# A change to a kernel

A Trainium2 kernel in Tile for eight cores. Each change is traced through the code before it is run; then its result is given, and at the end why.

## The inputs

From the reference program:

~~~python
kernel_name = 'mk_conv_attn_hybrid_d2_conv_nchw512_r2_a7524b'
~~~

The reference program's inputs, by name, type and shape, before any split over the cores:

~~~text
x: bfloat16 [2, 256, 32, 32]
L0_conv_norm_w: bfloat16 [256]
L0_conv_norm_b: bfloat16 [256]
L0_conv_wq: bfloat16 [256, 256]
L0_conv_bq: bfloat16 [256]
L0_conv_wk: bfloat16 [256, 256]
L0_conv_bk: bfloat16 [256]
L0_conv_wv: bfloat16 [256, 256]
L0_conv_bv: bfloat16 [256]
L0_conv_wp: bfloat16 [256, 256]
L0_conv_bp: bfloat16 [256]
L1_attn_Wq: bfloat16 [256, 256]
L1_attn_bq: bfloat16 [256]
L1_attn_Wk: bfloat16 [256, 256]
L1_attn_bk: bfloat16 [256]
L1_attn_Wv: bfloat16 [256, 256]
L1_attn_bv: bfloat16 [256]
L1_attn_Wo: bfloat16 [256, 256]
L1_attn_bo: bfloat16 [256]
L1_ffn_Wg: bfloat16 [256, 8]
L1_ffn_bg: bfloat16 [8]
L1_ffn_W1: bfloat16 [8, 256, 384]
L1_ffn_b1: bfloat16 [8, 384]
L1_ffn_W2: bfloat16 [8, 384, 256]
L1_ffn_b2: bfloat16 [8, 256]
~~~

## The kernel

This version passes the check below.

~~~python
import math
import ml_dtypes
import numpy as np
from concourse import bass, mybir
from concourse.libnrt import PhysicalAddress, get_dma_mask_from_physical, logical_to_physical_core_id
N, C, P = 1024, 256, 128
AF = mybir.ActivationFunctionType
ALU = mybir.AluOpType
AX = mybir.AxisListType
F32, BF, HF = mybir.dt.float32, mybir.dt.bfloat16, mybir.dt.float16
NB = ml_dtypes.bfloat16
GROUPS = [list(range(8))]
def input_shard_spec():
    return {"x": ("core_a", None, None, None)}
def _freqs():
    g = np.arange(256)
    even = 2 * g
    even[0] = 512
    odd = 2 * g + 1
    return [even, odd]
def _tables():
    fr = _freqs()
    t = np.arange(512).reshape(4, P)
    fwd = np.zeros((P, 2, 2, 4, 256))
    for par in range(2):
        ang = 2 * np.pi * ((t[:, :, None] * fr[par][None, None, :]) % N) / N
        fwd[:, par, 0] = np.cos(ang).transpose(1, 0, 2)
        fwd[:, par, 1] = np.sin(ang).transpose(1, 0, 2)
    fwd[:, 0, 1, :, 0] = 0.0
    f = np.stack([fr[j // 2][(j % 2) * P : (j % 2 + 1) * P] for j in range(4)], 1)
    w = np.where(f == 512, 1.0, 2.0) / 32.0
    blk = np.arange(9)
    a = 2 * np.pi * ((f[:, :, None] * blk) % 8) / 8
    ca, sa = np.cos(a) * w[:, :, None], np.sin(a) * w[:, :, None]
    t1 = np.stack([ca, -sa], 1)
    t2 = np.stack([-sa, -ca], 1)
    tw = np.stack([t1, t2], 1)
    tw = np.repeat(tw[:, :, :, :, None, :], 2, axis=4)
    r = np.arange(P)
    ang = 2 * np.pi * ((f[:, :, None] * r) % N) / N
    inv = np.stack([np.cos(ang), np.sin(ang)], 1)
    return fwd, tw, inv
def kernel(tc, ins, outs):
    nc = tc.nc
    out = outs[0]
    V, S, G, T, SY = nc.vector, nc.scalar, nc.gpsimd, nc.tensor, nc.sync
    ET = mybir.EngineType
    fwd_np, tw_np, inv_np = _tables()
    gn_np = np.kron(np.eye(16), np.ones((8, 8)) / 8.0)
    sel_np = np.kron(np.eye(2), np.ones((9, 9)))
    msk_np = np.tile(np.eye(9)[:, 0:8], (2, 1))[:, :, None] * sel_np[:, None, :]
    gn_d = nc.inline_tensor(np.concatenate([gn_np, gn_np / 2], 1).astype(np.float32), name="c_gn")
    tk_d = nc.inline_tensor(np.concatenate([msk_np.reshape(18, 144), np.kron(np.eye(2), np.eye(9)[:, 0:1])], 1).astype(np.float32), name="c_tk")
    ident_d = nc.inline_tensor(np.concatenate([np.eye(P), np.eye(P)[::-1]], 1).astype(np.float16), name="c_ident")
    identb_d = nc.inline_tensor(np.eye(P).astype(NB), name="c_identb")
    fwd_d = nc.inline_tensor(fwd_np.astype(np.float16), name="c_fwd")
    ti_np = np.concatenate([tw_np.reshape(P, -1), inv_np.reshape(P, -1)], 1)
    TW = tw_np.reshape(P, -1).shape[1]
    ti_d = nc.inline_tensor(ti_np.astype(np.float16), name="c_ti")
    wbuf = nc.dram_tensor("wbuf", [8, 18, P], HF)
    cwd = nc.dram_tensor("cwd", [4, 256], HF)
    from contextlib import ExitStack
    with ExitStack() as es:
        sb = es.enter_context(tc.sbuf_pool(name="sb", bufs=1))
        wk = es.enter_context(tc.sbuf_pool(name="wk", bufs=2))
        psT = es.enter_context(tc.psum_pool(name="psT", bufs=2))
        psA = es.enter_context(tc.psum_pool(name="psA", bufs=4))
        psB = es.enter_context(tc.psum_pool(name="psB", bufs=2))
        es.enter_context(tc.manual_schedule(engines={ET.PE, ET.Activation, ET.DVE, ET.SP}))
        _n = [0]
        def tile(shape, dt=HF, name=None):
            _n[0] += 1
            return sb.tile(shape, dt, name=name or f"t{_n[0]}")
        def pa(shape, dt=F32):
            _n[0] += 1
            return psA.tile(shape, dt, name=f"pa{_n[0]}", tag="a")
        def pb(shape, dt=F32):
            _n[0] += 1
            return psB.tile(shape, dt, name=f"pb{_n[0]}", tag="b")
        def mm(o, l, r, st, sp):
            T.matmul(o, l, r, start=st, stop=sp, skip_group_check=True)
        def cp(eng, o, i):
            if eng is S:
                S.copy(o, i)
            else:
                eng.tensor_copy(o, i)
        def collective(dst, src, **kw):
            with tc.collective(replica_groups=GROUPS, shared_outs=[dst], sems=1) as cc:
                (recv,) = cc.sems
                inc = cc.remote_dma_broadcast_einops(dst, src, remote_sem=recv, **kw)
                cc.wait_inc(recv, inc, acquire=[dst])
        nhalf = tile([P, 2], F32, name="nhalf")
        G.memset(nhalf[:], -0.5)
        eps = tile([P, 1], F32, name="eps")
        G.memset(eps[:], 1e-5)
        nident = tile([P, P], name="nident")
        zeros = tile([P, 512], name="zeros")
        V.memset(zeros[:], 0.0)
        vpid = V.partition_id()
        def warm(n, pool=None):
            if n:
                d = (pool or pb)([P, 512])
                for _ in range(n):
                    mm(d[:], zeros[:, 0:P], zeros[:], True, True)
        x_d = ins["x"][0].rearrange("(t p) h w -> p t (h w)", p=P)
        x_sb = tile([P, 2, N], BF, name="x_sb")
        x_loc = tile([P, 2, 256], BF, name="x_loc")
        ident2 = tile([P, 2 * P], name="ident2")
        ident, flip = ident2[:, 0:P], ident2[:, P : 2 * P]
        identb = tile([P, P], BF, name="identb")
        gnt = tile([P, 2 * P], F32, name="gnt")
        rowsA = tile([4, P], BF, name="rowsA")
        rowsC = tile([4, P], BF, name="rowsC")
        rowsB = tile([26, P], BF, name="rowsB")
        dume = tile([P, 1], F32, name="dume")
        xp = lambda t, h: dict(out=x_sb[:, t, h * 512 : h * 512 + 512], in_=x_d[:, t, h * 512 : h * 512 + 512])
        SY.dma_start(**xp(0, 0))
        S.dma_start(**xp(1, 0))
        SY.dma_start(**xp(0, 1))
        SY.dma_start(**xp(1, 1))
        S.activation(dume[:], zeros[:, 0:1], AF.Exp)
        gpid = G.partition_id()
        def rows(dst, names):
            for k, nm in enumerate(names):
                G.dma_start(out=dst[2 * k : 2 * k + 2, :], in_=ins[nm].rearrange("(t p) -> t p", p=P))
        rows(rowsA, ["L0_conv_norm_w", "L0_conv_norm_b"])
        G.dma_start(out=x_loc[:], in_=x_d[:, :, bass.ds((gpid % 4) * 256, 256)])
        rows(rowsC, ["L0_conv_bq", "L0_conv_bv"])
        G.dma_start(out=rowsB[0:2, :], in_=ins["L1_attn_bv"].rearrange("(t p) -> t p", p=P))
        G.dma_start(out=rowsB[2:26, :], in_=ins["L1_ffn_b1"].rearrange("x (t p) -> (x t) p", p=P))
        SY.dma_start(out=identb[:], in_=identb_d[:, :])
        SY.dma_start(out=gnt[:], in_=gn_d[:, :])
        def w2(name, eng):
            t = tile([P, 2, 256], BF, name="w_" + name)
            eng.dma_start(out=t[:], in_=ins[name].rearrange("(t p) c -> p t c", p=P))
            return t
        wk0 = w2("L0_conv_wk", SY)
        wq0 = w2("L0_conv_wq", SY)
        wp0 = w2("L0_conv_wp", SY)
        wv0 = w2("L0_conv_wv", SY)
        SY.dma_start(out=ident2[:], in_=ident_d[:, :])
        bpb = tile([P, 256], BF, name="bpb")
        bob = tile([P, 256], BF, name="bob")
        bgb = tile([P, 8], BF, name="bgb")
        b2_sb = tile([8, 256], BF, name="b2_sb")
        wg = tile([P, 2, 8], BF, name="wg")
        tkt = tile([18, 146], F32, name="tkt")
        SY.dma_start(out=bpb[:], in_=ins["L0_conv_bp"][:].unsqueeze(0).to_broadcast([P, 256]))
        wq1 = w2("L1_attn_Wq", SY)
        wk1 = w2("L1_attn_Wk", SY)
        wv1 = w2("L1_attn_Wv", SY)
        wo1 = w2("L1_attn_Wo", SY)
        SY.dma_start(out=bob[:], in_=ins["L1_attn_bo"][:].unsqueeze(0).to_broadcast([P, 256]))
        fwd = tile([P, 2, 2, 4, 256], name="fwd")
        for par in range(2):
            SY.dma_start(out=fwd[:, par], in_=fwd_d[:, par])
        ti = tile([P, ti_np.shape[1]], name="ti")
        SY.dma_start(out=ti[:], in_=ti_d[:, :])
        SY.dma_start(out=tkt[:], in_=tk_d[:, :])
        SY.dma_start(out=wg[:], in_=ins["L1_ffn_Wg"].rearrange("(t p) x -> p t x", p=P))
        SY.dma_start(out=bgb[:], in_=ins["L1_ffn_bg"][:].unsqueeze(0).to_broadcast([P, 8]))
        SY.dma_start(out=b2_sb[:], in_=ins["L1_ffn_b2"][:, :])
        w1 = [tile([P, 2, 384], BF, name=f"w1_{x}") for x in range(8)]
        w2_ = [tile([P, 3, 256], BF, name=f"w2_{x}") for x in range(8)]
        def stream(xs):
            for x in xs:
                SY.dma_start(out=w1[x][:], in_=ins["L1_ffn_W1"][x].rearrange("(t p) h -> p t h", p=P))
                SY.dma_start(out=w2_[x][:], in_=ins["L1_ffn_W2"][x].rearrange("(t p) e -> p t e", p=P))
        stream(range(2))
        twt = ti[:, 0:TW].rearrange("p (z ri j b k) -> p z ri j b k", z=2, ri=2, j=4, b=2)
        inv = ti[:, TW:].rearrange("p (ri j r) -> p ri j r", ri=2, j=4)
        st6 = tile([P, 3, 6], F32, name="st6")
        mv = tile([P, 2, 2], F32, name="mv")
        av = tile([P, 2], F32, name="av")
        junk = tile([P, 512], name="junk")
        S.activation(junk[:], x_sb[:, 1, 0:512], AF.Identity, scale=1.0 / 512, accum_out=av[:, 0:1])
        S.activation(junk[:], x_sb[:, 1, 0:512], AF.Square, scale=512**-0.5, accum_out=av[:, 1:2])
        V.bn_stats(st6[:, 0, :], x_sb[:, 0, 0:512])
        V.bn_stats(st6[:, 1, :], x_sb[:, 0, 512:])
        V.bn_stats(st6[:, 2, :], x_sb[:, 1, 512:])
        V.bn_aggr(mv[:, 0, :], st6[:, 0:2, :].rearrange("p a b -> p (a b)"))
        V.bn_aggr(mv[:, 1, :], st6[:, 2, :])
        for t in range(2):
            V.scalar_tensor_tensor(mv[:, t, 1:2], mv[:, t, 0:1], mv[:, t, 0:1], mv[:, t, 1:2], ALU.mult, ALU.add)
        def transp(srct, dst_fn, eng):
            for m in range(2):
                tp = pb([P, 256], BF)
                for k in range(2):
                    T.transpose(tp[:, k * P : k * P + P], srct[:, k, m * P : m * P + P], identb[:])
                dst_fn(m, tp, eng)
        warm(8, pa)
        gps = pb([P, 2, 2])
        mm(gps[:, 1, :], gnt[:, P : 2 * P], av[:], True, False)
        for t in range(2):
            mm(gps[:, t, :], gnt[:, t * P : t * P + P], mv[:, t, :], False, t == 1)
        gm2 = tile([P, 2], F32, name="gm2")
        gvar = tile([P, 2], F32, name="gvar")
        gmn = tile([P, 2], F32, name="gmn")
        V.tensor_copy(gmn[:], gps[:, :, 0])
        V.tensor_tensor(gm2[:], gmn[:], gmn[:], ALU.mult)
        V.scalar_tensor_tensor(gvar[:], gps[:, :, 1], 1e-6, gm2[:], ALU.add, ALU.subtract)
        grs = tile([P, 2], F32, name="grs")
        G.tensor_tensor(grs[:], gvar[:], nhalf[:], ALU.pow)
        colp = pb([P, 4], BF)
        T.transpose(colp[:], rowsA[:], identb[0:4, 0:4])
        cols = tile([P, 4], F32, name="cols")
        S.copy(cols[:], colp[:])
        nmw = tile([P, 2], F32, name="nmw")
        V.scalar_tensor_tensor(nmw[:], gmn[:], -1.0, cols[:, 0:2], ALU.mult, ALU.mult)
        warm(1, pa)
        atp = pa([P, 2, 256])
        for m in range(2):
            for k in range(2):
                mm(atp[:, m, :], wk0[:, k, m * P : m * P + P], wq0[:, k, :], k == 0, k == 1)
        at = tile([P, 2, 256], name="at")
        S.activation(at[:], atp[:], AF.Copy, scale=1.0 / 16)
        wpT = tile([P, 2, 256], name="wpT")
        transp(wp0, lambda m, tp, e: cp(e, wpT[:, m, :], tp[:]), S)
        warm(2, pa)
        colpC = pb([P, 4], BF)
        T.transpose(colpC[:], rowsC[:], identb[0:4, 0:4])
        colsb = tile([P, 4], BF, name="colsb")
        S.copy(colsb[:], colpC[:])
        dp = pb([P, 2])
        for m in range(2):
            for k in range(2):
                mm(dp[:, m : m + 1], wk0[:, k, m * P : m * P + P], colsb[:, k : k + 1], k == 0, k == 1)
        dcol = tile([P, 2], name="dcol")
        S.activation(dcol[:], dp[:], AF.Copy, scale=1.0 / 16)
        pvp = pa([P, 2, 256])
        for m in range(2):
            for k in range(2):
                mm(pvp[:, m, :], wv0[:, k, m * P : m * P + P], wpT[:, k, :], k == 0, k == 1)
        pvT = tile([P, 2, 256], name="pvT")
        vrb = tile([P, 256], name="vrb")
        S.activation(nident[:], ident, AF.Copy, scale=-1.0 / 256)
        ga = tile([P, 2], F32, name="ga")
        gb = tile([P, 2], F32, name="gb")
        V.tensor_tensor(ga[:], grs[:], cols[:, 0:2], ALU.mult)
        for t in range(2):
            V.scalar_tensor_tensor(gb[:, t : t + 1], nmw[:, t : t + 1], grs[:, t : t + 1], cols[:, 2 + t : 3 + t], ALU.mult, ALU.add)
        h_sb = tile([P, 2, N], name="h_sb")
        h_loc = tile([P, 2, 256], name="h_loc")
        def norm(dst, srct, t):
            V.tensor_scalar(dst, srct, ga[:, t : t + 1], gb[:, t : t + 1], ALU.mult, ALU.add)
        for t in range(2):
            norm(h_loc[:, t, :], x_loc[:, t, :], t)
        for t in range(2):
            norm(h_sb[:, t, 0:256], x_sb[:, t, 0:256], t)
        for t in range(2):
            G.tensor_scalar(h_sb[:, t, 512:1024], x_sb[:, t, 512:1024], ga[:, t : t + 1], gb[:, t : t + 1], ALU.mult, ALU.add)
        gp = [pa([P, 256]) for _ in range(2)]
        for k in range(2):
            for m in range(2):
                mm(gp[m][:], at[:, k, m * P : m * P + P], h_loc[:, k, :], k == 0, k == 1)
        crp = pb([P, 256])
        for k in range(2):
            mm(crp[:], dcol[:, k : k + 1].to_broadcast([P, P]), h_loc[:, k, :], k == 0, k == 1)
        g_sb = tile([P, 2, 256], name="g_sb")
        crb = tile([P, 256], name="crb")
        S.copy(g_sb[:, 0, :], gp[0][:])
        V.tensor_copy(g_sb[:, 1, :], gp[1][:])
        S.copy(crb[:], crp[:])
        S.copy(pvT[:], pvp[:])
        vrp = pb([P, 256])
        for k in range(2):
            mm(vrp[:], colsb[:, 2 + k : 3 + k].to_broadcast([P, P]), wpT[:, k, :], k == 0, k == 1)
        S.copy(vrb[:], vrp[:])
        for t in range(2):
            norm(h_sb[:, t, 256:512], x_sb[:, t, 256:512], t)
        st = tile([P, 2, 8], F32, name="st")
        e_sb = tile([P, 8, 256], name="e_sb")
        vp_sb = tile([P, 8, 256], name="vp_sb")
        def smm(o, its):
            for u, it in enumerate(its):
                for k in range(2):
                    mm(o[:, u, :], h_sb[:, k, it * P : it * P + P], g_sb[:, k, :], k == 0 and u == 0, False)
            mm(o[:], ident, crb[:].unsqueeze(1).to_broadcast([P, len(its), 256]), False, True)
            V.tensor_reduce(st[:, 0, its[0] : its[-1] + 1], o[:], AX.X, ALU.max, negate=True)
            for u, it in enumerate(its):
                S.activation(e_sb[:, it, :], o[:, u, :], AF.Exp, bias=st[:, 0, it : it + 1], accum_out=st[:, 1, it : it + 1])
        for it in range(8):
            smm(pa([P, 1, 256]), [it])
        colpB = pb([P, 26], BF)
        T.transpose(colpB[:], rowsB[:], identb[0:26, 0:26])
        b1c = tile([P, 24], F32, name="b1c")
        bvc = tile([P, 2], BF, name="bvc")
        str_ = tile([P, 8, 16], F32, name="str_")
        collective(str_[:], st[:].rearrange("p a b -> p (a b)"), repeat="R p f -> S p R f")
        for i2 in range(4):
            vp = pa([P, 2, 256])
            for u in range(2):
                it = i2 * 2 + u
                for k in range(2):
                    mm(vp[:, u, :], h_sb[:, k, it * P : it * P + P], pvT[:, k, :], k == 0 and u == 0, False)
            mm(vp[:], ident, vrb[:].unsqueeze(1).to_broadcast([P, 2, 256]), False, True)
            if i2 < 3:
                cp(V if i2 < 2 else S, vp_sb[:, i2 * 2 : i2 * 2 + 2, :], vp[:])
        tps = [psT.tile([P, 256], F32, name=f"tps{t}", tag="t") for t in range(2)]
        for t in range(2):
            mm(tps[t][:], identb[:], bpb[:], True, False)
            for k in range(2):
                mm(tps[t][:, k * P : k * P + P], x_loc[:, k, t * P : t * P + P], identb[:], False, False)
        V.tensor_copy(bvc[:], colpB[:, 0:2])
        V.tensor_copy(b1c[:], colpB[:, 2:26])
        own = str_[:, bass.ds((vpid // 4) * 4, 4), :]
        nm = tile([P, 8], F32, name="nm")
        V.tensor_reduce(nm[:], own[:, :, 0:8].rearrange("p r k -> p k r"), AX.X, ALU.min)
        dl = tile([P, 4, 8], F32, name="dl")
        V.tensor_tensor(dl[:, 0:4, :], nm[:].unsqueeze(1).to_broadcast([P, 4, 8]), own[:, :, 0:8], ALU.subtract)
        ex = tile([P, 4, 8], F32, name="ex")
        S.activation(ex[:], dl[:], AF.Exp)
        V.tensor_copy(w1[2][0:1, 0, 0:1], str_[0:1, 0, 0:1])
        stream(range(2, 6))
        V.tensor_tensor(dl[:, 0:4, :], ex[:, 0:4, :], own[:, :, 8:16], ALU.mult)
        den = tile([P, 8], F32, name="den")
        V.tensor_reduce(den[:], dl[:, 0:4, :].rearrange("p r k -> p k r"), AX.X, ALU.add)
        V.reciprocal(den[:], den[:])
        exo = ex[:, bass.ds(vpid % 4, 1), :].rearrange("p a b -> p (a b)")
        fs = tile([P, 8], F32, name="fs")
        vf = tile([P, 8, 256], name="vf")
        wqk = tile([P, 2, 8, 64], name="wqk")
        wvT = tile([P, 2, 256], name="wvT")
        woT = tile([P, 2, 256], name="woT")
        jobs = []
        for z, w in enumerate([wq1, wk1, wv1, wo1]):
            for m in range(2):
                if z < 2:
                    jobs.append((w, m, wqk[:, m, :, z * 32 : z * 32 + 32], 1))
                else:
                    jobs.append((w, m, (wvT, woT)[z - 2][:, m, :], 0))
        def wjob(eng=S):
            w, m, dst, heads = jobs.pop(0)
            tp = pb([P, 256], BF)
            for k in range(2):
                T.transpose(tp[:, k * P : k * P + P], w[:, k, m * P : m * P + P], identb[:])
            cp(eng, dst, tp[:].rearrange("p (h d) -> p h d", h=8) if heads else tp[:])
        wjob()
        wjob()
        for it in range(6):
            if it < 2:
                own_f = ex[:, bass.ds(vpid % 4, 1), it : it + 1].rearrange("p a b -> p (a b)")
                V.tensor_scalar(vf[:, it, :], vp_sb[:, it, :], den[:, it : it + 1], own_f, ALU.mult, ALU.mult)
            else:
                V.tensor_scalar(vf[:, it, :], vp_sb[:, it, :], fs[:, it : it + 1], None, ALU.mult)
            if it == 0:
                V.tensor_tensor(fs[:], den[:], exo, ALU.mult)
        for it in range(6, 8):
            S.activation(vf[:, it, :], vp[:, it - 6, :], AF.Copy, scale=fs[:, it : it + 1])
        wjob()
        wjob()
        snd = tile([P, 2, 8, 64], name="snd")
        sndv = tile([P, 2, 8, 32], name="sndv")
        lnT1 = tile([P, 2, 256], name="lnT1")
        def scaled(eng, o, i, rs):
            if eng is S:
                S.activation(o, i, AF.Copy, scale=rs)
            else:
                V.tensor_scalar(o, i, rs, None, ALU.mult)
        lns, qks = [], []
        t16 = tile([P, 2, 256], name="t16")
        sm = tile([P, 2], name="sm")
        def tmm(t, it):
            mm(tps[t][:], e_sb[:, it, t * P : t * P + P], vf[:, it, :], False, it == 7)
        def qk(t):
            qp = pa([P, 8, 64])
            for k in range(2):
                mm(qp[:].rearrange("p a b -> p (a b)"), lnT1[:, k, t * P : t * P + P], wqk[:, k].rearrange("p a b -> p (a b)"), k == 0, k == 1)
            qks.append(qp)
        def ln1(t):
            with nc.allow_low_precision(reason="the sum is rounded once, as the matmul operand"):
                S.activation(t16[:, t, :], tps[t][:], AF.Copy, accum_out=sm[:, t : t + 1])
            s6 = tile([P, 6], F32)
            m2 = tile([P, 2], F32)
            ve = tile([P, 1], F32)
            rs = tile([P, 1], F32)
            V.bn_stats(s6[:], tps[t][:])
            V.bn_aggr(m2[:], s6[:])
            V.tensor_scalar(ve[:], m2[:, 1:2], 1e-5, None, ALU.add)
            G.tensor_tensor(rs[:], ve[:], nhalf[:, 0:1], ALU.pow)
            lns.append((None, rs[:]))
        def ctr(t):
            tp = pb([P, 2, P])
            for k in range(2):
                mm(tp[:, k, :], t16[:, t, k * P : k * P + P], ident, k == 0, False)
            for k in range(2):
                mm(tp[:, k, :], sm[:, t : t + 1].to_broadcast([P, P]), nident[:], False, k == 1)
            return tp
        for it in range(4):
            for t in range(2):
                tmm(t, it)
        for t in range(2):
            for it in range(4, 8):
                tmm(t, it)
        ln1(0)
        tp = ctr(0)
        ln1(1)
        S.copy(lnT1[:, :, 0:P], tp[:])
        tp = ctr(1)
        S.copy(lnT1[:, :, P : 2 * P], tp[:])
        qk(0)
        qk(1)
        scaled(S, snd[:, 0], qks[0][:], lns[0][1])
        scaled(V, snd[:, 1, 0:4], qks[1][:, 0:4], lns[1][1])
        scaled(S, snd[:, 1, 4:8], qks[1][:, 4:8], lns[1][1])
        wjob(V)
        wjob(V)
        vps = pa([P, 2, 256])
        for t in range(2):
            for k in range(2):
                mm(vps[:, t, :], lnT1[:, k, t * P : t * P + P], wvT[:, k, :], k == 0 and t == 0, k == 1)
        wjob()
        wjob()
        allr = [tile([P, 8, 256], BF, name=f"allr{c}") for c in range(2)]
        rcv = tile([P, 8, 2, 64], name="rcv")
        collective(rcv[:], snd[:], rearrange="R p t S f -> S p R t f")
        rq = rcv[:].rearrange("p (b k) t f -> p b (k t) f", b=2)
        for t in range(2):
            scaled((V, S)[t], sndv[:, t].rearrange("p h d -> p (h d)"), vps[:, t, :], lns[t][1])
        rcvv = tile([P, 8, 2, 32], name="rcvv")
        collective(rcvv[:], sndv[:], rearrange="R p t S f -> S p R t f")
        rv = rcvv[:].rearrange("p (b k) t f -> p (b k t) f", b=2)
        warm(5, pa)
        u = tile([P, 2, 4, 2, 64], name="u")
        G.tensor_copy(w1[6][0:1, 0, 0:1], rcv[0:1, 0, 0, 0:1])
        stream(range(6, 8))
        for par, op in enumerate([ALU.add, ALU.subtract]):
            V.tensor_tensor(u[:, par].rearrange("p k b f -> p b k f"), rq[:, :, 0:4, :], rq[:, :, 4:8, :], op)
        fq = tile([P, 2, 8, 2, 32], name="fq")
        pr = tile([P, 2, 8, 2, 32], name="pr")
        z = tile([P, 2, 8], F32, name="z")
        lt = tile([P, 2, 2, 8, 9], name="lt")
        cps = pb([18, P])
        for par in range(2):
            for ri in range(2):
                fp = pa([P, 2, P])
                for hf in range(2):
                    for k in range(4):
                        mm(fp[:, hf, :], fwd[:, par, ri, k, hf * P : hf * P + P], u[:, par, k].rearrange("p b f -> p (b f)"), k == 0, k == 3)
                S.activation(
                    fq[:, ri, par * 4 : par * 4 + 4].rearrange("p j q d -> p (j q d)"),
                    fp[:].rearrange("p h f -> p (h f)"),
                    AF.Copy,
                    scale=1.0 / 32,
                )
        cx0 = tile([P, 3, 4, 32], name="cx0")
        j0, j1 = slice(0, 4), slice(4, 8)
        def pr0(js):
            V.tensor_tensor(pr[:, 0, js].rearrange("p j r d -> p r j d"), fq[:, :, js, 0, :], fq[:, :, js, 1, :], ALU.mult)
        def lts(E, par, js):
            for q in range(2):
                E.tensor_tensor(
                    lt[:, q, :, js],
                    twt[:, q, :, par * 2 : par * 2 + 2].rearrange("p ri j b k -> p ri (j b) k"),
                    z[:, q, js].unsqueeze(1).unsqueeze(3).to_broadcast([P, 2, 4, 9]),
                    ALU.mult,
                )
        G.tensor_tensor(cx0[:, 0], fq[:, 0, j0, 0, :], fq[:, 1, j0, 1, :], ALU.mult)
        G.tensor_tensor(cx0[:, 1], fq[:, 1, j0, 0, :], fq[:, 0, j0, 1, :], ALU.mult)
        G.tensor_tensor(cx0[:, 2], cx0[:, 0], cx0[:, 1], ALU.subtract)
        pr0(j0)
        V.tensor_reduce(z[:, 0, j0], pr[:, 0, j0].rearrange("p j r d -> p j (r d)"), AX.X, ALU.add)
        V.tensor_tensor(pr[:, 1, j1, 0, :], fq[:, 0, j1, 0, :], fq[:, 1, j1, 1, :], ALU.mult)
        pr0(j1)
        V.tensor_reduce(z[:, 1, j0], cx0[:, 2], AX.X, ALU.add)
        lts(G, 0, j0)
        V.scalar_tensor_tensor(pr[:, 1, j1, 1, :], fq[:, 1, j1, 0, :], -1.0, fq[:, 0, j1, 1, :], ALU.mult, ALU.mult)
        V.tensor_reduce(z[:, :, j1], pr[:, :, j1].rearrange("p z j r d -> p z j (r d)"), AX.X, ALU.add)
        lts(V, 1, j1)
        v2 = tile([P, 2, 16, 32], name="v2")
        vfp = pa([P, 2, 8, 32])
        mm(vfp[:].rearrange("p b m d -> p (b m d)"), flip, rv.rearrange("p m d -> p (m d)"), True, True)
        for d in range(2):
            S.copy(v2[:, :, d * 8 : d * 8 + 8, :], vfp[:])
        warm(6, pa)
        n = 0
        for par in range(2):
            for q in range(2):
                for j in range(par * 2, par * 2 + 2):
                    for ri in range(2):
                        mm(cps[:], lt[:, q, ri, 2 * j : 2 * j + 2, :].rearrange("p b k -> p (b k)"), inv[:, ri, j, :], n == 0, n == 15)
                        n += 1
        cand = tile([18, 16], F32, name="cand")
        co2 = tile([18, P], F32, name="co2")
        cbp = pb([18, 8, 16])
        def spread(h):
            for blk in range(8):
                mm(cbp[:, blk, h * 8 : h * 8 + 8], tkt[:, blk * 18 : blk * 18 + 18], cand[:, h * 8 : h * 8 + 8], True, True)
        V.max(cand[:, 0:8], cps[:])
        V.match_replace(co2[:], cand[:, 0:8], cps[:], -3.0e38)
        warm(1, pa)
        spread(0)
        V.max(cand[:, 8:16], co2[:])
        spread(1)
        cbf = cbp[:].rearrange("p a b -> p (a b)")
        top = tile([18, 16], F32, name="top")
        co3 = tile([18, P], F32, name="co3")
        V.max(top[:, 0:8], cbf)
        V.match_replace(co3[:], top[:, 0:8], cbf, -3.0e38)
        ntop = tile([18, 1], F32, name="ntop")
        V.tensor_scalar(ntop[:], top[:, 0:1], -1.0, None, ALU.mult)
        V.max(top[:, 8:16], co3[:])
        e13 = tile([18, 13], F32, name="e13")
        zs = tile([18, 1], F32, name="zs")
        ec = tile([18, P], F32, name="ec")
        S.activation(ec[:], cps[:], AF.Exp, bias=ntop[:])
        S.activation(e13[:], top[:, 0:13], AF.Exp, bias=ntop[:], accum_out=zs[:])
        wr = tile([18, P], name="wr")
        V.scalar_tensor_tensor(wr[:], cps[:], top[:, 12:13], ec[:], ALU.is_ge, ALU.mult)
        V.reciprocal(zs[:], zs[:])
        orp = pb([P, 256])
        mm(orp[:], identb[:], bob[:], True, False)
        for k in range(2):
            mm(orp[:], bvc[:, k : k + 1].to_broadcast([P, P]), woT[:, k, :], False, k == 1)
        orb = tile([P, 256], name="orb")
        S.copy(orb[:], orp[:])
        for t in range(2):
            mm(tps[t][:], ident, orb[:], False, False)
        rzp = pb([P, 2])
        T.matmul(rzp[:], zs[:].to_broadcast([18, P]), tkt[:, 144:146], start=True, stop=True)
        rz = tile([P, 2], F32, name="rz")
        V.tensor_copy(rz[:], rzp[:])
        warm(6, pa)
        tz = tile([P, 2, N], name="tz")
        with tc.collective(replica_groups=GROUPS, shared_outs=[wbuf[:, :, :], tz[:, 0, :], tz[:, 1, :]], sems=3) as cc:
            inc = cc.remote_dma_broadcast_einops(wbuf[:, :, :], wr[:], remote_sem=cc.sems[0], repeat="R p f -> S R p f")
            cc.wait_inc(cc.sems[0], inc, acquire=[wbuf[:, :, :]])
            for arm in tc.SwitchCoreId([ET.Pool], n=256):
                me = arm.logical % 8
                mask = get_dma_mask_from_physical(arm.pa.phys, arm.pa.phys)
                for b in range(2):
                    win = bass.AP(wbuf[:, :, :].tensor, (me * 18 + b * 9) * 128 + 1, [[1, P], [1, N]])
                    cc.remote_dma(tz[:, b, :], win, remote_sem=cc.sems[1 + b], pid=arm.pa.pnc, routing_id=arm.pa.rid, dma_engine_mask=mask)
            n_eng = bin(mask).count("1")
            for b in range(2):
                cc.wait_inc(cc.sems[1 + b], n_eng, acquire=[tz[:, b, :]])
        snd2 = tile([P, 8, 2, 32], name="snd2")
        for b in range(2):
            ctp = pa([P, 8, 32])
            for d in range(8):
                mm(
                    ctp[:].rearrange("p m d -> p (m d)"),
                    tz[:, b, d * P : d * P + P],
                    v2[:, b, 7 - d : 15 - d, :].rearrange("p m d -> p (m d)"),
                    d == 0,
                    d == 7,
                )
            scaled((S, V)[b], snd2[:, b * 4 : b * 4 + 4].rearrange("p s t d -> p (s t d)"), ctp[:].rearrange("p m d -> p (m d)"), rz[:, b : b + 1])
        rc2 = tile([P, 2, 8, 32], name="rc2")
        collective(rc2[:], snd2[:], rearrange="R p S t f -> S p t R f")
        dumg = tile([P, 1], F32, name="dumg")
        S.activation(dumg[:], zeros[:, 0:1], AF.Sqrt)
        warm(6)
        cxT = tile([P, 2, 256], name="cxT")
        tpx = []
        for t in range(2):
            tp = pb([P, 2, P], HF)
            cx = rc2[:, t].rearrange("p h d -> p (h d)")
            for k in range(2):
                T.transpose(tp[:, k, :], cx[:, k * P : k * P + P], ident)
            cp((V, S)[t], cxT[:, :, t * P : t * P + P], tp[:])
        for t in range(2):
            for k in range(2):
                mm(tps[t][:], cxT[:, k, t * P : t * P + P], woT[:, k, :], False, k == 1)
        lnT2 = tile([P, 2, 256], name="lnT2")
        t1 = tile([P, 2, 256], name="t1")
        m2 = tile([P, 2, 2], F32, name="m2")
        ve = tile([P, 2], F32, name="ve")
        rs = tile([P, 2], name="rs")
        nmean = tile([P, 2], name="nmean")
        s6s = []
        for t in range(2):
            s6 = tile([P, 6], F32)
            V.bn_stats(s6[:], tps[t][:])
            S.copy(t1[:, t, :], tps[t][:])
            s6s.append(s6)
        for t in range(2):
            V.bn_aggr(m2[:, t, :], s6s[t][:])
        S.activation(ve[:], m2[:, :, 1], AF.Sqrt, bias=eps[:])
        V.tensor_scalar(nmean[:], m2[:, :, 0], -1.0, None, ALU.mult)
        with nc.allow_low_precision(reason="rounded once, as the matmul operand"):
            V.reciprocal(rs[:], ve[:])
        ops = [psT.tile([P, 256], F32, name=f"ops{c}", tag="t") for c in range(2)]
        tc2 = tile([P, 2, 256], name="tc2")
        for t in range(2):
            tp = pb([P, 2, P])
            for k in range(2):
                mm(tp[:, k, :], t1[:, t, k * P : k * P + P], ident, k == 0, False)
            for k in range(2):
                mm(tp[:, k, :], nmean[:, t : t + 1].to_broadcast([P, P]), ident, False, k == 1)
            cp(S, tc2[:, :, t * P : t * P + P], tp[:])
        S.activation(dumg[:], zeros[:, 0:1], AF.Gelu)
        rsp = pa([P, 2, P])
        for t in range(2):
            mm(rsp[:, t, :], rs[:, t : t + 1].to_broadcast([P, P]), ident, t == 0, True)
        for t in range(2):
            V.tensor_tensor(
                lnT2[:, :, t * P : t * P + P],
                tc2[:, :, t * P : t * P + P],
                rsp[:, t, :].unsqueeze(1).to_broadcast([P, 2, P]),
                ALU.mult,
            )
        for c in range(2):
            mm(ops[c][:], ident, zeros[:, 0:256], True, False)
            for t in range(2):
                mm(ops[c][:, t * P : t * P + P], t1[:, t, c * P : c * P + P], ident, False, False)
        gl = {}
        gs = {}
        def up(i2):
            hp = pa([P, 2, 256])
            for v in range(2):
                x, m = divmod(i2 * 2 + v, 3)
                for k in range(2):
                    mm(hp[:, v, :], w1[x][:, k, m * P : m * P + P], lnT2[:, k, :], k == 0, k == 1)
            for v in range(2):
                x, m = divmod(i2 * 2 + v, 3)
                if m == 0:
                    gl[x] = wk.tile([P, 3, 256], HF, name="gl", tag=f"gl{x % 2}")
                S.activation(gl[x][:, m, :], hp[:, v, :], AF.Gelu, bias=b1c[:, i2 * 2 + v : i2 * 2 + v + 1])
        def gate(x):
            gs[x] = tile([P, 3, 256], name=f"gs{x}")
            V.tensor_tensor(gs[x][:], gl[x][:], cwb[:, x, :].unsqueeze(1).to_broadcast([P, 3, 256]), ALU.mult)
        cw = tile([P, 2, 8], name="cw")
        scp = pb([P, 2, 8])
        mm(scp[:], identb[:], bgb[:].unsqueeze(1).to_broadcast([P, 2, 8]), True, False)
        for t in range(2):
            for k in range(2):
                mm(scp[:, t, :], lnT2[:, k, t * P : t * P + P], wg[:, k, :], False, k == 1)
        m8 = tile([P, 2, 8], F32, name="m8")
        mb = tile([P, 2], F32, name="mb")
        th = tile([P, 2, 8], F32, name="th")
        for t in range(2):
            V.max(m8[:, t, :], scp[:, t, :])
        for t in range(2):
            V.tensor_scalar(mb[:, t : t + 1], m8[:, t, 0:1], m8[:, t, 1:2], -0.5, ALU.add, ALU.mult)
        for t in range(2):
            S.activation(th[:, t, :], scp[:, t, :], AF.Tanh, bias=mb[:, t : t + 1])
        V.tensor_scalar(th[:], th[:], 0.5, 0.5, ALU.mult, ALU.add)
        for t in range(2):
            V.scalar_tensor_tensor(cw[:, t, :], scp[:, t, :], m8[:, t, 1:2], th[:, t, :], ALU.is_ge, ALU.mult)
        cwb = tile([P, 8, 256], name="cwb")
        def cwmm(x2):
            cp_ = pb([P, 2, 256])
            for uu in range(2):
                x = x2 * 2 + uu
                for t in range(2):
                    mm(cp_[:, uu, t * P : t * P + P], cw[:, t, x : x + 1].to_broadcast([P, P]), ident, True, True)
            V.tensor_copy(cwb[:, x2 * 2 : x2 * 2 + 2, :], cp_[:])
        cwT = tile([8, 256], name="cwT")
        def down(c, x):
            for k in range(3):
                mm(ops[c][:], w2_[x][:, k, c * P : c * P + P], gs[x][:, k, :], False, x == 7 and k == 2)
        def base(c):
            mm(ops[c][:], b2_sb[:, c * P : c * P + P], cwT[:], False, False)
        for i2 in range(3):
            up(i2)
        ctp2 = pb([8, 256], HF)
        for t in range(2):
            T.transpose(ctp2[:, t * P : t * P + P], cw[:, t, :], ident)
        V.tensor_copy(cwT[:], ctp2[:])
        SY.dma_start(out=cwd[:, :], in_=cwT[4:8, :])
        SY.dma_start(out=cwb[:, 4:8, :], in_=cwd[:, :].unsqueeze(0).to_broadcast([P, 4, 256]))
        up(3)
        for x in range(2):
            cp_ = pb([P, 256])
            for t in range(2):
                mm(cp_[:, t * P : t * P + P], cw[:, t, x : x + 1].to_broadcast([P, P]), ident, t == 0, True)
            V.tensor_copy(cwb[:, x, :], cp_[:])
            gate(x) if x == 0 else None
        up(4)
        gate(1)
        up(5)
        down(0, 0)
        cwmm(1)
        up(6)
        gate(2)
        base(0)
        base(1)
        down(0, 1)
        up(7)
        gate(3)
        down(0, 2)
        up(8)
        gate(4)
        down(0, 3)
        up(9)
        gate(5)
        down(0, 4)
        up(10)
        gate(6)
        down(1, 0)
        up(11)
        gate(7)
        down(0, 5)
        down(1, 1)
        down(0, 6)
        down(1, 2)
        down(0, 7)
        fin = tile([P, 2, 256], BF, name="fin")
        of = out.rearrange("b (c p) h w -> p b c (h w)", p=P)
        chip = lambda arm, r: PhysicalAddress.from_phys(
            logical_to_physical_core_id(arm.logical - arm.logical % 8 + r, arm.node_id_4), node_id=arm.node_id_4
        )
        with tc.collective(replica_groups=GROUPS, shared_outs=[a[:] for a in allr], sems=2) as cc:
            def finish(c):
                S.copy(fin[:, c, :], ops[c][:])
                for arm in tc.SwitchCoreId([ET.Pool, ET.SP], n=256):
                    me, dst = arm.logical % 8, chip(arm, 0)
                    mask = get_dma_mask_from_physical(arm.pa.phys, dst.phys)
                    cc.remote_dma(allr[c][:, me, :], fin[:, c, :], remote_sem=cc.sems[c], pid=dst.pnc, routing_id=dst.rid, dma_engine_mask=mask)
                    if me == 0:
                        total = sum(bin(get_dma_mask_from_physical(chip(arm, r).phys, dst.phys)).count("1") for r in range(8))
                        cc.wait_inc(cc.sems[c], total, acquire=[allr[c][:]])
                        for b in range(2):
                            SY.dma_start(
                                out=of[:, b, c, :].rearrange("p (q n) -> p q n", q=4),
                                in_=allr[c][:, b * 4 : b * 4 + 4, :],
                            )
            finish(0)
            for x in range(3, 8):
                down(1, x)
            finish(1)
~~~

## The check

Each version is built for the chip and then run in the instruction-level simulator with its race detector on. The run must end, and the outputs must be finite and agree with the reference within bounds. A version can fail by a data race, a semaphore race, a deadlock, NaN or inf, wrong values, a read of memory that it has not written, or a refusal by the build. The simulator fills memory that was never written with NaN and refuses most reads of bytes that still belong to an earlier tile. Tile gives a tile its slot at its first write; tiles of one tag take their slots in the order in which the code first writes them, while other ready work may be reordered; a deadlock over slots is found when the kernel is built. The race detector takes semaphore waits and drains, with what follows from them, as order. Queue order serves between TensorE's matmuls and transposes, except in the row-tile case below; on another engine it does not order a compute instruction's write after an earlier compute instruction's read, whatever the distance. It also counts as data races, when nothing orders them, two engines on one PSUM bank and 32-partition quadrant, reads included; two matmuls from different row tiles of one tiling mode into one bank and quadrant; and two Pool instructions in which different Q7 cores both read or both write the same 16 partitions, the cores being counted from each operand's start partition. A wait on an engine's compute instruction covers its earlier compute instructions. Most reads of SBUF or PSUM bytes last written under another tensor's name are refused, padding included.

## Change 1, to the kernel above

~~~diff
--- before.py
+++ after.py
@@ -126,8 +126,6 @@
         rows(rowsA, ["L0_conv_norm_w", "L0_conv_norm_b"])
         G.dma_start(out=x_loc[:], in_=x_d[:, :, bass.ds((gpid % 4) * 256, 256)])
         rows(rowsC, ["L0_conv_bq", "L0_conv_bv"])
-        G.dma_start(out=rowsB[0:2, :], in_=ins["L1_attn_bv"].rearrange("(t p) -> t p", p=P))
-        G.dma_start(out=rowsB[2:26, :], in_=ins["L1_ffn_b1"].rearrange("x (t p) -> (x t) p", p=P))
         SY.dma_start(out=identb[:], in_=identb_d[:, :])
         SY.dma_start(out=gnt[:], in_=gn_d[:, :])
         def w2(name, eng):
@@ -201,6 +199,8 @@
         V.scalar_tensor_tensor(gvar[:], gps[:, :, 1], 1e-6, gm2[:], ALU.add, ALU.subtract)
         grs = tile([P, 2], F32, name="grs")
         G.tensor_tensor(grs[:], gvar[:], nhalf[:], ALU.pow)
+        G.dma_start(out=rowsB[0:2, :], in_=ins["L1_attn_bv"].rearrange("(t p) -> t p", p=P))
+        G.dma_start(out=rowsB[2:26, :], in_=ins["L1_ffn_b1"].rearrange("x (t p) -> (x t) p", p=P))
         colp = pb([P, 4], BF)
         T.transpose(colp[:], rowsA[:], identb[0:4, 0:4])
         cols = tile([P, 4], F32, name="cols")
@@ -216,7 +216,7 @@
         S.activation(at[:], atp[:], AF.Copy, scale=1.0 / 16)
         wpT = tile([P, 2, 256], name="wpT")
         transp(wp0, lambda m, tp, e: cp(e, wpT[:, m, :], tp[:]), S)
-        warm(2, pa)
+        warm(3, pa)
         colpC = pb([P, 4], BF)
         T.transpose(colpC[:], rowsC[:], identb[0:4, 0:4])
         colsb = tile([P, 4], BF, name="colsb")
@@ -227,10 +227,6 @@
                 mm(dp[:, m : m + 1], wk0[:, k, m * P : m * P + P], colsb[:, k : k + 1], k == 0, k == 1)
         dcol = tile([P, 2], name="dcol")
         S.activation(dcol[:], dp[:], AF.Copy, scale=1.0 / 16)
-        pvp = pa([P, 2, 256])
-        for m in range(2):
-            for k in range(2):
-                mm(pvp[:, m, :], wv0[:, k, m * P : m * P + P], wpT[:, k, :], k == 0, k == 1)
         pvT = tile([P, 2, 256], name="pvT")
         vrb = tile([P, 256], name="vrb")
         S.activation(nident[:], ident, AF.Copy, scale=-1.0 / 256)
@@ -261,6 +257,10 @@
         S.copy(g_sb[:, 0, :], gp[0][:])
         V.tensor_copy(g_sb[:, 1, :], gp[1][:])
         S.copy(crb[:], crp[:])
+        pvp = pa([P, 2, 256])
+        for m in range(2):
+            for k in range(2):
+                mm(pvp[:, m, :], wv0[:, k, m * P : m * P + P], wpT[:, k, :], k == 0, k == 1)
         S.copy(pvT[:], pvp[:])
         vrp = pb([P, 256])
         for k in range(2):
@@ -295,14 +295,12 @@
                     mm(vp[:, u, :], h_sb[:, k, it * P : it * P + P], pvT[:, k, :], k == 0 and u == 0, False)
             mm(vp[:], ident, vrb[:].unsqueeze(1).to_broadcast([P, 2, 256]), False, True)
             if i2 < 3:
-                cp(V if i2 < 2 else S, vp_sb[:, i2 * 2 : i2 * 2 + 2, :], vp[:])
+                cp(V if i2 < 1 else S, vp_sb[:, i2 * 2 : i2 * 2 + 2, :], vp[:])
         tps = [psT.tile([P, 256], F32, name=f"tps{t}", tag="t") for t in range(2)]
         for t in range(2):
             mm(tps[t][:], identb[:], bpb[:], True, False)
             for k in range(2):
                 mm(tps[t][:, k * P : k * P + P], x_loc[:, k, t * P : t * P + P], identb[:], False, False)
-        V.tensor_copy(bvc[:], colpB[:, 0:2])
-        V.tensor_copy(b1c[:], colpB[:, 2:26])
         own = str_[:, bass.ds((vpid // 4) * 4, 4), :]
         nm = tile([P, 8], F32, name="nm")
         V.tensor_reduce(nm[:], own[:, :, 0:8].rearrange("p r k -> p k r"), AX.X, ALU.min)
@@ -335,8 +333,6 @@
             for k in range(2):
                 T.transpose(tp[:, k * P : k * P + P], w[:, k, m * P : m * P + P], identb[:])
             cp(eng, dst, tp[:].rearrange("p (h d) -> p h d", h=8) if heads else tp[:])
-        wjob()
-        wjob()
         for it in range(6):
             if it < 2:
                 own_f = ex[:, bass.ds(vpid % 4, 1), it : it + 1].rearrange("p a b -> p (a b)")
@@ -347,8 +343,6 @@
                 V.tensor_tensor(fs[:], den[:], exo, ALU.mult)
         for it in range(6, 8):
             S.activation(vf[:, it, :], vp[:, it - 6, :], AF.Copy, scale=fs[:, it : it + 1])
-        wjob()
-        wjob()
         snd = tile([P, 2, 8, 64], name="snd")
         sndv = tile([P, 2, 8, 32], name="sndv")
         lnT1 = tile([P, 2, 256], name="lnT1")
@@ -389,9 +383,14 @@
         for it in range(4):
             for t in range(2):
                 tmm(t, it)
+            if it >= 2:
+                wjob(V)
         for t in range(2):
             for it in range(4, 8):
                 tmm(t, it)
+            wjob(V)
+        V.tensor_copy(bvc[:], colpB[:, 0:2])
+        V.tensor_copy(b1c[:], colpB[:, 2:26])
         ln1(0)
         tp = ctr(0)
         ln1(1)
@@ -472,7 +471,7 @@
         mm(vfp[:].rearrange("p b m d -> p (b m d)"), flip, rv.rearrange("p m d -> p (m d)"), True, True)
         for d in range(2):
             S.copy(v2[:, :, d * 8 : d * 8 + 8, :], vfp[:])
-        warm(6, pa)
+        warm(5, pa)
         n = 0
         for par in range(2):
             for q in range(2):
@@ -520,7 +519,7 @@
         T.matmul(rzp[:], zs[:].to_broadcast([18, P]), tkt[:, 144:146], start=True, stop=True)
         rz = tile([P, 2], F32, name="rz")
         V.tensor_copy(rz[:], rzp[:])
-        warm(6, pa)
+        warm(5, pa)
         tz = tile([P, 2, N], name="tz")
         with tc.collective(replica_groups=GROUPS, shared_outs=[wbuf[:, :, :], tz[:, 0, :], tz[:, 1, :]], sems=3) as cc:
             inc = cc.remote_dma_broadcast_einops(wbuf[:, :, :], wr[:], remote_sem=cc.sems[0], repeat="R p f -> S R p f")
@@ -667,56 +666,63 @@
                 mm(cp_[:, t * P : t * P + P], cw[:, t, x : x + 1].to_broadcast([P, P]), ident, t == 0, True)
             V.tensor_copy(cwb[:, x, :], cp_[:])
             gate(x) if x == 0 else None
+        gate(1)
         up(4)
-        gate(1)
         up(5)
+        gate(2)
         down(0, 0)
         cwmm(1)
         up(6)
-        gate(2)
         base(0)
         base(1)
+        gate(3)
+        up(7)
         down(0, 1)
-        up(7)
-        gate(3)
-        down(0, 2)
         up(8)
         gate(4)
-        down(0, 3)
+        down(0, 2)
         up(9)
         gate(5)
+        up(10)
+        down(0, 3)
+        up(11)
+        gate(6)
         down(0, 4)
-        up(10)
-        gate(6)
+        gate(7)
         down(1, 0)
-        up(11)
-        gate(7)
         down(0, 5)
         down(1, 1)
+        down(1, 2)
         down(0, 6)
-        down(1, 2)
+        down(1, 3)
+        down(1, 4)
         down(0, 7)
         fin = tile([P, 2, 256], BF, name="fin")
         of = out.rearrange("b (c p) h w -> p b c (h w)", p=P)
         chip = lambda arm, r: PhysicalAddress.from_phys(
             logical_to_physical_core_id(arm.logical - arm.logical % 8 + r, arm.node_id_4), node_id=arm.node_id_4
         )
-        with tc.collective(replica_groups=GROUPS, shared_outs=[a[:] for a in allr], sems=2) as cc:
+        with tc.collective(replica_groups=GROUPS, shared_outs=[a[:] for a in allr], sems=3) as cc:
             def finish(c):
                 S.copy(fin[:, c, :], ops[c][:])
                 for arm in tc.SwitchCoreId([ET.Pool, ET.SP], n=256):
                     me, dst = arm.logical % 8, chip(arm, 0)
                     mask = get_dma_mask_from_physical(arm.pa.phys, dst.phys)
-                    cc.remote_dma(allr[c][:, me, :], fin[:, c, :], remote_sem=cc.sems[c], pid=dst.pnc, routing_id=dst.rid, dma_engine_mask=mask)
+                    parts = [(0, P)] if c == 0 else [(0, 64), (64, P)]
+                    for i, (lo, hi) in enumerate(parts):
+                        cc.remote_dma(
+                            allr[c][lo:hi, me, :], fin[lo:hi, c, :], remote_sem=cc.sems[c + i], pid=dst.pnc, routing_id=dst.rid, dma_engine_mask=mask
+                        )
                     if me == 0:
                         total = sum(bin(get_dma_mask_from_physical(chip(arm, r).phys, dst.phys)).count("1") for r in range(8))
-                        cc.wait_inc(cc.sems[c], total, acquire=[allr[c][:]])
-                        for b in range(2):
-                            SY.dma_start(
-                                out=of[:, b, c, :].rearrange("p (q n) -> p q n", q=4),
-                                in_=allr[c][:, b * 4 : b * 4 + 4, :],
-                            )
+                        for i, (lo, hi) in enumerate(parts):
+                            cc.wait_inc(cc.sems[c + i], total, acquire=[allr[c][lo:hi]])
+                            for b in range(2):
+                                SY.dma_start(
+                                    out=of[lo:hi, b, c, :].rearrange("p (q n) -> p q n", q=4),
+                                    in_=allr[c][lo:hi, b * 4 : b * 4 + 4, :],
+                                )
             finish(0)
-            for x in range(3, 8):
+            for x in range(5, 8):
                 down(1, x)
             finish(1)
~~~

### Trace

1. The diff, hunk by hunk.
- The two `rowsB` DMAs move behind `G.tensor_tensor(grs...)` on Pool.
- `warm(2, pa)` becomes `warm(3, pa)`, and two later `warm(6, pa)` become 5 (tag "a").
- `pvp` and its four matmuls move behind `S.copy(crb[:], crp[:])` (tag "a").
- The copy of `vp` for i2=1 moves from V to S.
- The `bvc`/`b1c` copies out of `colpB` (tag "b", two slots) move behind four `wjob(V)` calls.
- Four `wjob()` calls on S become four `wjob(V)` calls among the `tmm` calls.
- The FFN tail reorders `gate`, `up`, `down` around `cwmm(1)`; it touches `cwb`, `gl`, `gs`, `ops`.
- `finish` uses three semaphores; c=1 is sent as partition halves 0:64 and 64:128. The last loop is `range(5, 8)`.

2. `rowsB`. Its only reader is `T.transpose(colpB[:], rowsB[:], ...)`, much later than the new place. The DMAs write rows 0:2 and 2:26, all 26, under the same name. Tile tracks the dependence. Closed.

3. `warm`. Each call makes one tile and repeats a start/stop matmul on `zeros`, which V's memset fills. Only the repeat counts change.

4. `pvp`. Its readers and operands are `wv0` (DMA), `wpT` (S copies in `transp`, earlier), and `S.copy(pvT[:], pvp[:])`, directly after. Tag "a" order becomes warm, warm, atp, warm, gp0, gp1, pvp, then the score tiles. Does S wait on something queued behind it? `S.copy(crb)` needs only `crp`, issued on PE before `pvp`; then `pvT` needs `pvp`. There is no cycle. In its bank the m=1 start clears bits of m=0, but m=0 is complete by then and, as the Trainium skill's PSUM page states, only bits and not data are cleared. Closed.

5. The `vp` copies. i2=0 goes to V, 1 and 2 to S, and 3 stays in PSUM for `vf[6:8]`. Each tile is its own bank, so V and S do not meet there. `vp_sb[:, 2:4]` is read by V for `vf` 2 and 3, and Tile places the wait. Closed.

6. `colpB` and the job tiles. Could the two slots of tag "b" lock up? `colpB` is held until V reaches the `bvc` and `b1c` copies, which now stand after four `wjob(V)` copies on V. Job 1 takes the slot left by `vrp`. Job 2 finds `colpB` still live; with slots taken from a free pool it takes job 1's slot once V has copied job 1. V's copy 1 stands behind `vf` 0 to 5 and waits only for PE's job 1. PE then runs on to `tmm` it=3, job 2, and so on, so the single slot cycles four times, after which the `colpB` copies free the other one. No cycle follows from a free pool. A strict rotation would make job 2 wait on `colpB` and lock, but allocation is from free slots.

7. Job count. it=2 and it=3 give two, t=0 and t=1 give two, then two `wjob(V)` and two `wjob()`: 8 jobs for a list of 8. The first four are wq1 and wk1 into `wqk`, all before `qk(0)`. `wvT` is filled before `vps`. V reads bf16 PSUM and writes SBUF fp16, which is legal. `bvc` is first read at `orp` and `b1c` at `up(0)`, both later. Closed.

8. FFN tail, who writes `cwb`. The writers are: `SY.dma_start(out=cwb[:, 4:8, :], ...)` for experts 4 to 7; the loop `for x in range(2)` with `V.tensor_copy(cwb[:, x, :], cp_[:])` for 0 and 1; and `cwmm(1)` with `V.tensor_copy(cwb[:, x2 * 2 : x2 * 2 + 2, :], cp_[:])` for 2 and 3. `cwmm` is called only once.

9. FFN tail by hand. The order after the loop is now `gate(1)`, `up(4)`, `up(5)`, `gate(2)`, `down(0, 0)`, `cwmm(1)`, `up(6)`.
- `gate(1)`: expert 1 uses units 3, 4, 5, made by `up(1)` and `up(2)`; `cwb[:, 1]` is written by the loop. Good.
- `gate(2)`: `gl[2]` uses units 6, 7, 8, from `up(3)` and `up(4)`; good. It also reads `cwb[:, 2, :]`. Is that written? The loop wrote only 0 and 1, the DMA writes 4 to 7, and `cwmm(1)` stands two lines later. Nothing has written it.
- V is under `manual_schedule` with DVE in its set, so V executes `gate(2)` before the copies of `cwmm(1)`. Tile's tracking follows code order: it sees a read followed by a write (WAR), so it cannot place the later write ahead of the read.
- The old order had `cwmm(1)`, `up(6)`, `gate(2)`, so this block did rest on that order.

10. Could those bytes hold something finite? `cwb` is one tile of `sb` with a name of its own, [P, 8, 256] fp16, and slice 2 occupies bytes 1024 to 1536 of its row in each partition. No earlier write under that name reaches them. They hold the NaN fill; if the reads were let through, the product with `gl[2]` would go to `gs[2]`, then through `down(0, 2)` and `down(1, 2)` into both `ops` tiles and the output.

11. Remaining gates. `gate(3)` (units 9 to 11, `up(4)` and `up(5)`) is after `cwmm(1)`. `gate(4)` (12 to 14) follows `up(8)`, `gate(5)` (15 to 17) `up(9)`, and `gate(6)` and `gate(7)` (18 to 23) `up(11)`. Tags `gl0` and `gl1` have two slots each: x=4 in `up(6)` needs `gl[0]` released by `gate(0)`, x=6 in `up(9)` needs `gate(2)`, x=7 in `up(10)` needs `gate(3)`. All come earlier. `down(1, x)` covers 0 to 4 and then 5 to 7.

12. `finish`. c=0 uses semaphore 0; c=1 uses 1 for 0:64 and 2 for 64:128, within `sems=3`. Each half adds the engine count of its mask once per sender, and `total` sums the eight senders, the same arithmetic as the whole send. Each wait acquires just the half that the following two DMAs read. No fault shows.

13. Weighing. The read of `cwb[:, 2, :]` by `gate(2)` is certain on every schedule and is the first fault met in execution; the slot question of step 6 closes under free-pool allocation. The NaN that would appear downstream is its consequence. The forecast is a read of memory never written, with NaN on the way as the nearest other label.

Verdict before the run: it reads memory that it has not written, or goes out of bounds (chance of passing: 3 in 100).

### Result

The version read memory that it had not written, or went out of bounds.

~~~text
concourse.bass_interp.WorkerFailure: Worker process crashed during simulation: 1 (exit code 1), 2 (exit code 1), 3 (exit code 1), 4 (exit code 1), 5 (exit code 1), 6 (exit code 1), 7 (exit code 1), 8 (exit code 1)
Worker 1 raised RuntimeError: Attempt to read data for sbuf tensor cwb_1345 (id: 141) accessed memory that's uninitialized
(The other workers' errors are in this exception's `raised`, and on stderr.)
~~~

## Trying a fix

Steps 9 and 10 found this fault. Worker 1's message names sbuf tensor `cwb_1345` (id 141), the tile `cwb`; the read is `gate(2)` on `cwb[:, 2, :]`, ahead of `cwmm(1)`. The repair must put that writer first; no other gate precedes its slice's writer.

~~~diff
--- before.py
+++ after.py
@@ -670,7 +670,7 @@
         up(4)
         up(5)
-        gate(2)
         down(0, 0)
         cwmm(1)
+        gate(2)
         up(6)
         base(0)
~~~

The vector engine now copies slices 2 and 3 of `cwb` before `gate(2)` reads slice 2. `cwmm(1)` needs only `cw`, `ident` and a slot of tag "b", so it waits on nothing behind it. `gate(2)` still comes before `up(9)`, whose expert 6 needs a free `gl0` slot. No tile or semaphore count changes. What the first stop may have hidden is the tail: the split send of `finish(1)` and its counts on semaphores 1 and 2, which add up as before. Chance of passing: 90 in 100.

The patched version passed the check.

The pass confirms that the order of `cwmm(1)` and `gate(2)` was the fault, and the rest of the change ran along with it, though no hunk was tested alone and the patched version was not run on a chip. The patch cures it. It gives up only the earlier place of `gate(2)`, ahead of the V copy in `cwmm(1)`; `gate(2)` still stands before `up(6)`.

## Why change 1 failed

The rule is from the check's text: most reads need an earlier write of their bytes under that name, and this one does. The passing kernel had `cwmm(1)` before `gate(2)`, and that order protected the read. On a chip (not run) the same V order would multiply expert 2's activations by leftover SBUF bytes, and `down(0, 2)` and `down(1, 2)` would carry them into both output halves.

The trace in hindsight. The forecast was right, and by the real cause. Steps 8 and 9 decided it: the list of `cwb` writers, then `gate(2)` traced before `cwmm(1)`. The byte range 1024 to 1536 and the count of 8 jobs recount correctly. Step 6 rested on free-slot allocation for `colpB` and the four `wjob(V)` tiles. The build got past it, since the failure came in simulation, and the patched version, which keeps those lines, passed. That pass also bears out steps 4 and 12, the moved `pvp` and the halved send, in the simulator.

To carry over. When gates or other consumers are moved earlier in a hand-ordered schedule, list every writer of each slice of a tile filled in pieces (here `cwb` by loop, DMA and `cwmm`) and check that the moved read still follows the writer of its own slice.
